# A change to a kernel

A Trainium2 kernel in raw Bass. Each change is traced through the code before it is run; then its result is given, and at the end why.

## The inputs

From the reference program:

~~~python
kernel_name = 'mk_metaformer_d1_conv_nchw512_r4_78ee2f'
~~~

The reference program's inputs, by name, type and shape:

~~~text
x: float32 [8, 128, 32, 32]
L0_conv_wq: float32 [128, 128]
L0_conv_bq: float32 [128]
L0_conv_wk: float32 [128, 128]
L0_conv_bk: float32 [128]
L0_conv_wv: float32 [128, 128]
L0_conv_bv: float32 [128]
L0_conv_wo: float32 [128, 128]
L0_conv_bo: float32 [128]
L0_ffn_wg: float32 [128, 16]
L0_ffn_w0: float32 [16, 128, 256]
L0_ffn_w1: float32 [16, 128, 256]
L0_ffn_wo: float32 [16, 256, 128]
~~~

## The kernel

This version passes the check below. Parts that the changes do not touch are left out, as marked.

~~~python
from contextlib import ExitStack
import concourse.bass as bass
from concourse import mybir
F32 = mybir.dt.float32
F32R = mybir.dt.float32r
BF16 = mybir.dt.bfloat16
F16 = mybir.dt.float16
I32 = mybir.dt.int32
U32 = mybir.dt.uint32
ALU = mybir.AluOpType
ACT = mybir.ActivationFunctionType
AX = mybir.AxisListType
P = 128
WS = 8
TPC = 4
CHUNK = TPC * P
RING = 8
HALF = RING // 2
LAG = 4
class Ticks:
    def __init__(self):
        self.base, self.count = 0, 0
    def up(self, n=1):
        self.count += n
        return self.base + self.count
    def now(self):
        return self.base + self.count
def emit(nc, x, wq, bq, wk, bk, wv, bv, wo, bo, wg, w0, w1, w2, out):
    B, C, H, W = x.shape
    E, D, M = w0.shape
    assert C == P and D == P and M == 2 * P and H * W % CHUNK == 0
    GROUPS = 2
    NCH = B * H * W // CHUNK // GROUPS
    NT = NCH * TPC
    PAIRS = 2 * NT * P
    TILES = -(-(PAIRS // P + E - 1) // RING) * RING
    ROUNDS = TILES // RING
    MID = NT * P // 2
    assert MID <= 2048
    STEPS = NCH + LAG
    SPB = H * W // CHUNK
    SCALE = float(C) ** -0.5
    LN_C_EPS, LN_T_EPS = 1e-6, 1e-5
    tn_dram = [nc.dram_tensor(f"normed_{g}", (NT * P, D), F32, kind="Internal").ap() for g in range(GROUPS)]
    y_dram = [nc.dram_tensor(f"expert_rows_{g}", (TILES * P, D), F32, kind="Internal").ap() for g in range(GROUPS)]
    with ExitStack() as ctx:
        def sb(name, shape, dt=F32):
            return ctx.enter_context(nc.sbuf_tensor(name, shape, dt))
        def sem(name):
            return ctx.enter_context(nc.semaphore(name))
        ident = sb("ident", [P, P])
        ones_row = sb("ones_row", [1, P])
        ones_f = sb("ones_f", [P, P])
# ... lines 54 to 63 left out
        raw = sb("raw", [P, 4, P])
        wqT = sb("wqT", [P, P])
        wkT = sb("wkT", [P, P])
        woT = sb("woT", [P, P])
        wvo = sb("wvo", [P, P])
        bcols = sb("bcols", [P, 3])
        bo_row = sb("bo_row", [1, P])
        bv_b = sb("bv_b", [P, P])
        bvo = sb("bvo", [P, P])
        wg_sb = sb("wg_sb", [P, E])
        w01 = sb("w01", [P, E, 2 * M])
        w_hi = sb("w_hi", [P, E, 2 * M], F32R)
        w_lo = w01[:, :, :].bitcast(F32R)
# ... lines 77 to 84 left out
        mv = sb("mv", [P, 2, TPC, 2])
# ... lines 86 to 88 left out
        rs = sb("rs", [P, 2, TPC])
        nb = sb("nb", [P, 2, TPC])
        xn = sb("xn", [P, TPC, P])
# ... lines 92 to 98 left out
        pT = sb("pT", [P, CHUNK])
        den = sb("den", [P, TPC])
        tn_sb = sb("tn_sb", [P, TPC, D])
        tnT = sb("tnT", [P, CHUNK])
        best = sb("best", [P, TPC, 8])
        best_i = sb("best_i", [P, TPC, 8], U32)
        dm = sb("dm", [P, NT])
        ex = sb("ex", [P, NT])
        ex1 = sb("ex1", [P, NT])
        oh = sb("oh", [P, 2, NT, E], BF16)
        both = sb("both", [P, NT, E], BF16)
        cnt = q_sb[:, :].rearrange("p (e j) -> p e j", e=E)
        upto = k_sb[:, :].rearrange("p (e j) -> p e j", e=E)
# ... lines 112 to 125 left out
        slot_i = sb("slot_i", [P, GROUPS, NT, 2], I32)
# ... lines 127 to 134 left out
        xg = sb("xg", [P, RING, D])
        x_hi = sb("x_hi", [P, 2, P], F32R)
        x_lo = sb("x_lo", [P, 2, P], F32R)
        sil = xn[:, :, :].rearrange("p (a k) d -> p a (k d)", a=2)
        hid = vo_sb[:, :, :].rearrange("p (a k) d -> p a (k d)", a=2)
        hT = pT[:, :].rearrange("p (a m) -> p a m", a=2)
        cidx = sb("cidx", [P, 2, 2, 2], I32)
        yg = xg[:, :, :].rearrange("p (j k) d -> p j k d", k=2)
        o1 = sb("o1", [P, TPC, D])
        o2 = sb("o2", [P, TPC, D])
        bank = [ctx.enter_context(nc.psum_tensor(f"bank{n}", [P, CHUNK], F32)) for n in range(8)]
        XT, XNT, Q, K, VO, S, PT, Y = bank
        OT, TNT = XT, PT
        LG = Y[:, 0:TPC * E]
        DN = S[:, 0:TPC]
        def by_tile(b):
            return b[:, :].rearrange("p (j n) -> p j n", j=TPC)
        w_in = sem("w_in"); e_in = sem("e_in"); e_hi = sem("e_hi"); e_lo = sem("e_lo"); x_in = [sem(f"x_in{n}") for n in range(GROUPS + 2)]
        pool_c = sem("pool_c"); vec = sem("vec")
        wt_ps = sem("wt_ps"); wt_sb = sem("wt_sb"); wvo_ps = sem("wvo_ps"); wvo_sb = sem("wvo_sb")
        xw_ok = sem("xw_ok")
        xt_ps = sem("xt_ps"); x_ok = sem("x_ok");
        stats = sem("stats"); xn_ok = sem("xn_ok")
        xnt_ps = sem("xnt_ps"); xnt_ok = sem("xnt_ok")
        q_ps = sem("q_ps"); k_ps = sem("k_ps"); vo_ps = sem("vo_ps"); qk_ok = sem("qk_ok"); vo_ok = sem("vo_ok")
        s_ps = sem("s_ps"); sc_ok = sem("sc_ok"); p_ok = sem("p_ok")
        pt_ps = sem("pt_ps"); pt_ok = sem("pt_ok")
        dn_ps = sem("dn_ps"); y_ps = sem("y_ps"); den_ok = sem("den_ok"); t_ok = sem("t_ok");
        tn_ok = sem("tn_ok"); tn_out = sem("tn_out");
        tnt_ps = sem("tnt_ps"); tnt_ok = sem("tnt_ok")
        lg_ps = sem("lg_ps"); lg_ok = sem("lg_ok")
        both_ok = sem("both_ok"); rank_ps = sem("rank_ps"); cnt_ok = sem("cnt_ok"); dm_ok = sem("dm_ok")
        ex_ok = sem("ex_ok"); exp_ok = sem("exp_ok"); src_ok = sem("src_ok")
        sel_ok = sem("sel_ok"); sel_used = sem("sel_used")
        gidx_ok = sem("gidx_ok"); xg_in = [sem(f"xg_in{u}") for u in range(RING)]
        xgt_ps = sem("xgt_ps"); xgt_ok = sem("xgt_ok"); xlo_ok = sem("xlo_ok")
        h_ps = sem("h_ps"); sil_ok = sem("sil_ok"); hid_ok = sem("hid_ok")
        ht_ps = sem("ht_ps"); ht_ok = sem("ht_ok"); ye_ps = sem("ye_ps"); ye_ok = sem("ye_ok")
        y_out = sem("y_out")
        cidx_ok = sem("cidx_ok"); yg_in = [sem(f"yg_in{j}") for j in range(TPC)]
        o_ok = sem("o_ok"); ot_ps = sem("ot_ps"); ot_half = sem("ot_half"); ot_ok = sem("ot_ok"); o_out = sem("o_out")
        NCONST = 14
        block = ctx.enter_context(nc.Block())
        def wait_apart(eng, *waits):
            waits = [(s, v if isinstance(v, int) else eng.to_reg(v)) for s, v in waits]
            eng.wait_ge(pool_c, NCONST)
            for s, v in waits:
                eng.wait_ge(s, v)
        def wait_past(eng, s, v):
            if not (isinstance(v, int) and v <= 0):
                eng.wait_ge(s, v)
        def by_window(a):
            return a.rearrange("c a (s h w k) -> c (a s) w h k", h=WS, w=W // WS, k=WS)
        def conv_steps(eng, g, step, ticks=None):
            def at(i, k):
                return k <= i < NCH + k
            lo = LAG if g > 0 or ticks is not None else LAG + 1
            for i in range(STEPS):
                if i < lo or i >= NCH - 1:
                    step(i, g * NCH + i, [at(i, k) for k in range(LAG + 1)], g > 0 and at(i, 1), g > 0 and at(i, 2))
                elif i == lo:
                    looped(eng, lo, NCH - 1, lambda i: step(i, g * NCH + i, [True] * (LAG + 1), g > 0, g > 0), ticks)
        def ahead(i, live):
            return live[0] and not (isinstance(i, int) and i == NCH - 1)
        def looped(eng, lo, hi, body, ticks=None):
            if ticks is None:
                with eng.Fori(lo, hi) as i:
                    body(i)
                return
            ticks.base, ticks.count = ticks.now(), 0
            start = ticks.base
            body(lo)
            per = ticks.count
            with eng.Fori(lo + 1, hi) as i:
                ticks.base, ticks.count = (i - lo) * per + start, 0
                body(i)
                assert ticks.count == per
            ticks.base, ticks.count = start + per * (hi - lo), 0
        @block.sync
        def _(sp):
            x_v = x.rearrange("b c (s h) w -> c b s (h w)", s=SPB)
            x_s = x_sb[:, :, :].rearrange("c (b s) t -> c b s t", s=SPB)
            out_v = out.rearrange("b c (s h) w -> c b s (h w)", s=SPB)
            sp.dma_start(x_s[:, 0, 0, :], x_v[:, 0, 0, :]).then_inc(x_in[0], 16)
            for n, w in enumerate((wq, wk, wo, wv)):
                sp.dma_start(raw[:, n, :], w).then_inc(w_in, 16)
            sp.dma_start(bo_row[:, :], bo.rearrange("(a c) -> a c", a=1)).then_inc(w_in, 16)
            for n, b in enumerate((bq, bk, bv)):
                sp.dma_start(bcols[:, n:n + 1], b.rearrange("(c a) -> c a", a=1)).then_inc(w_in, 16)
            sp.dma_start(x_s[:, 0, 1:SPB, :], x_v[:, 0, 1:SPB, :]).then_inc(x_in[1], 16)
            sp.dma_start(wg_sb[:, :], wg).then_inc(w_in, 16)
            half = B // GROUPS
            sp.dma_start(x_s[:, 1:half, :, :].rearrange("c b s t -> c b (s t)"),
                         x_v[:, 1:half, :, :].rearrange("c b s t -> c b (s t)")).then_inc(x_in[2], 16)
            for g in range(1, GROUPS):
                sp.dma_start(x_s[:, g * half:(g + 1) * half, :, :].rearrange("c b s t -> c b (s t)"),
                             x_v[:, g * half:(g + 1) * half, :, :].rearrange("c b s t -> c b (s t)")
                             ).then_inc(x_in[g + 2], 16)
            sp.dma_start(w01[:, :, 0:M], w0.rearrange("e d m -> d e m")).then_inc(e_in, 16)
            sp.dma_start(w01[:, :, M:2 * M], w1.rearrange("e d m -> d e m")).then_inc(e_in, 16)
            for k in range(2):
                sp.dma_start(w2_sb[:, :, k * D:(k + 1) * D],
                             w2[:, k * P:(k + 1) * P, :].rearrange("e m d -> m e d")).then_inc(e_in, 16)
            def tn_store(g, n):
                sp.wait_ge(tn_ok, n + 1)
                rows = tn_dram[g].rearrange("(n j p) d -> p n j d", p=P, j=TPC)
                sp.dma_start(rows[:, bass.ds(n - g * NCH, 1), :, :], tn_sb[:, :, :].unsqueeze(1)).then_inc(tn_out, 16)
            def out_store(n):
                wait_apart(sp, (ot_ok, n + 1))
                dst = out.rearrange("b c (s h) w -> c b s (h w)", s=SPB)
                sp.dma_start(dst[:, bass.ds(n // SPB, 1), bass.ds(n % SPB, 1), :],
                             x_sb[:, bass.ds(n, 1), :].unsqueeze(1)).then_inc(o_out, 16)
            def step(g):
                def run(i, n, live, back, turn):
                    if turn:
                        out_store(n - NCH - 2)
                    if live[3]:
                        tn_store(g, n - 3)
                return run
            def y_store(g, r, half):
                n = (g * ROUNDS + r) * 2 + half
                sp.wait_ge(ye_ok, (n + 1) * HALF)
                rows = y_dram[g].rearrange("(r a u p) d -> p r a u d", p=P, a=2, u=HALF)
                sp.dma_start(rows[:, bass.ds(r, 1), half, :, :], ys[:, half:half + 1, :, :]).then_inc(y_out, 16)
                wait_apart(sp, (y_out, (n + 1) * 16))
            def y_round(g):
                def run(r):
                    y_store(g, r, 0)
                    y_store(g, r, 1)
                return run
            for g in range(GROUPS):
                conv_steps(sp, g, step(g))
                looped(sp, 0, ROUNDS, y_round(g))
            looped(sp, (GROUPS - 1) * NCH, GROUPS * NCH, out_store)
            sp.wait_ge(tn_out, GROUPS * NCH * 16)
            sp.wait_ge(y_out, GROUPS * ROUNDS * 32)
            sp.wait_ge(o_out, GROUPS * NCH * 16)
        @block.gpsimd
        def _(pool):
            made = Ticks()
            def make(ins):
                ins.then_inc(pool_c, 1)
                made.up()
            def count(dst, pattern, base_=0, per_partition=0):
                make(pool.iota(dst, pattern, base=base_, channel_multiplier=per_partition,
                               allow_small_or_imprecise_dtypes=True))
# ... lines 281 to 302 left out
            count(iota_te[:, :, :], [[1, TILES], [0, E]])
            def gather_half(g, r, half, opening=False):
                n = g * ROUNDS + r
                us = range(half * HALF, (half + 1) * HALF)
                if not opening:
                    for u in us:
                        pool.wait_ge(xg_in[u], n * 16)
                pool.tensor_copy(gidx[:, half, :], src_i[:, bass.ds(r * RING + half * HALF, HALF)]).then_inc(gidx_ok, 1)
                for u in us:
                    free = [] if opening else [(xgt_ps, (n - 1) * RING + u + 1)]
                    wait_apart(pool, (gidx_ok, n * 2 + half + 1), *free)
                    pool.indirect_dma_start(
                        out=xg[:, u, :], out_offset=None, in_=tn_dram[g],
                        in_offset=bass.IndirectOffsetOnAxis(ap=gidx[:, half, u % HALF:u % HALF + 1], axis=0)
                    ).then_inc(xg_in[u], 16)
            def gather_round(g):
                def run(r, opening=False):
                    gather_half(g, r, 0, opening)
                    gather_half(g, r, 1, opening)
                return run
            def gather_back(g):
                def run(i, opening=False):
                    n = g * NCH + i
                    for half in range(2):
                        js = range(half * 2, half * 2 + 2)
                        if not opening:
                            for j in js:
                                pool.wait_ge(yg_in[j], n * 32)
                        pool.tensor_copy(cidx[:, half, :, :],
                                         slot_i[:, g, bass.ds(i * TPC + half * 2, 2), :]).then_inc(cidx_ok, 1)
                        free = [] if opening else [(o_ok, (n - 1) * 2 + half + 1)]
                        wait_apart(pool, (cidx_ok, n * 2 + half + 1), *free)
                        for j in js:
                            for k in range(2):
                                pool.indirect_dma_start(
                                    out=yg[:, j, k, :], out_offset=None, in_=y_dram[g],
                                    in_offset=bass.IndirectOffsetOnAxis(ap=cidx[:, half, j % 2, k:k + 1], axis=0)
                                ).then_inc(yg_in[j], 16)
                return run
            pool.wait_ge(e_in, 4 * 16)
            pool.tensor_copy(w_hi[:, :, :], w01[:, :, :]).then_inc(e_hi, 1)
            pool.wait_ge(e_hi, 1)
            pool.tensor_tensor(w_lo, w01[:, :, :], w_hi[:, :, :].bitcast(F32), ALU.subtract).then_inc(e_lo, 1)
            for g in range(GROUPS):
                pool.wait_ge(src_ok, g + 1)
                pool.wait_ge(tn_out, (g + 1) * NCH * 16)
                gather_round(g)(0, opening=(g == 0))
                looped(pool, 1, ROUNDS, gather_round(g))
                pool.wait_ge(y_out, (g + 1) * ROUNDS * 32)
                gather_back(g)(0, opening=(g == 0))
                looped(pool, 1, NCH, gather_back(g))
        @block.tensor
        def _(pe):
            def transposes(dst, srcs, ready):
                for j, s in enumerate(srcs):
                    mm = pe.transpose(dst[:, j * P:(j + 1) * P], s, ident[:, :])
                mm.then_inc(ready, 1)
            tiles = [slice(j * P, (j + 1) * P) for j in range(TPC)]
            pe.wait_ge(pool_c, NCONST)
            pe.wait_ge(w_in, 9 * 16)
            transposes(Q, [raw[:, n, :] for n in range(3)], wt_ps)
            pe.wait_ge(wt_sb, 2)
            pe.matmul(K[:, 0:P], raw[:, 3, :], woT[:, :], start=True, stop=True)
            pe.matmul(K[:, P:2 * P], bv_b[:, :], woT[:, :], start=True, stop=False)
            pe.matmul(K[:, P:2 * P], ones_row[:, :], bo_row[:, :], start=False, stop=True).then_inc(wvo_ps, 1)
            pe.wait_ge(wvo_sb, 4)
            def step(g):
                def run(i, n, live, back, turn):
                    if live[1]:
                        pe.wait_ge(xn_ok, n)
                        wait_past(pe, xnt_ok, n - 1)
                        transposes(XNT, [xn[:, j, :] for j in range(TPC)], xnt_ps)
                    if live[4]:
                        pe.wait_ge(tnt_ok, n - 3)
                        pe.wait_ge(t_ok, n - 2 if live[3] else (g + 1) * NCH)
                        wait_past(pe, lg_ok, n - 4)
                        for j, t in enumerate(tiles):
                            mm = pe.matmul(LG[:, j * E:(j + 1) * E], tnT[:, t], wg_sb[:, :], start=True, stop=True)
                        mm.then_inc(lg_ps, 1)
                    if live[1]:
                        pe.wait_ge(xnt_ok, n)
                        wait_past(pe, qk_ok, 2 * (n - 1))
                        pe.matmul(Q[:, :], wqT[:, :], xnT[:, :], start=True, stop=True).then_inc(q_ps, 1)
                    if live[2]:
                        pe.wait_ge(p_ok, n - 1)
                        wait_past(pe, tnt_ok, n - 3)
                        transposes(PT, [prob[:, j, :] for j in range(TPC)], pt_ps)
                    if live[1]:
                        pe.matmul(K[:, :], wkT[:, :], xnT[:, :], start=True, stop=True).then_inc(k_ps, 1)
                    if turn:
                        pe.wait_ge(x_ok, n + 1 if live[0] else (g + 1) * NCH)
                        turn_back(n - NCH - 2)
                    if live[2]:
                        pe.wait_ge(pt_ok, n - 1)
                        for j, t in enumerate(tiles):
                            mm = pe.matmul(DN[:, j:j + 1], pT[:, t], ones_f[:, 0:1], start=True, stop=True)
                        mm.then_inc(dn_ps, 1)
                        pe.wait_ge(vo_ok, n - 1)
                        wait_past(pe, lg_ok, n - 3)
                        for j, t in enumerate(tiles):
                            mm = pe.matmul(Y[:, t], pT[:, t], vo_sb[:, j, :], start=True, stop=True)
                        mm.then_inc(y_ps, 1)
                    if live[1]:
                        wait_past(pe, vo_ok, n - 1)
                        for t in tiles:
                            mm = pe.matmul(VO[:, t], xnT[:, t], wvo[:, :], start=True, stop=True)
                        mm.then_inc(vo_ps, 1)
                    if live[1]:
                        pe.wait_ge(qk_ok, 2 * n)
                        wait_past(pe, den_ok, n - 1)
                        for t in tiles:
                            mm = pe.matmul(S[:, t], q_sb[:, t], k_sb[:, t], start=True, stop=True)
                        mm.then_inc(s_ps, 1)
                    if ahead(i, live):
                        pe.wait_ge(x_ok, n + 1)
                        if g > 0:
                            wait_past(pe, ot_ok, (g - 1) * NCH + i - 1)
                        token_rows(n + 1)
                    if live[3]:
                        pe.wait_ge(tn_ok, n - 2)
                        pe.wait_ge(pt_ok, n - 1 if live[2] else (g + 1) * NCH)
                        transposes(TNT, [tn_sb[:, j, :] for j in range(TPC)], tnt_ps)
                return run
            def token_rows(n):
                pe.wait_ge(xw_ok, 2 * (n + 1))
                transposes(XT, [xw[:, t] for t in tiles], xt_ps)
            def turn_back(n):
                pe.wait_ge(o_ok, 2 * (n + 1))
                transposes(OT, [o2[:, j, :] for j in range(TPC)], ot_ps)
            hi_v = w_hi[:, :, :].rearrange("p e n -> p (e n)")
            lo_v = w_lo.rearrange("p e n -> p (e n)")
            w2_v = w2_sb[:, :, :].rearrange("p e n -> p (e n)")
            expert_of = [pe.alloc_register(f"expert_of_tile{u}_{k}") for u in range(RING) for k in range(2)]
            def load_experts(r, half):
                pe.load(expert_of[half * RING:(half + 1) * RING],
                        exp_at[0:1, bass.ds(r * RING + half * HALF, HALF), :].rearrange("p u k -> p (u k)"))
            def expert(u, k):
                return pe.snap(expert_of[u % RING * 2 + k], min_val=0, max_val=(E - 1) * 2 * M // (k + 1))
            def expert_round(g, r, start=False, end=False):
                n0 = (g * ROUNDS + r) * RING
                def turn_x(u):
                    n = n0 + u
                    pe.wait_ge(xg_in[u % RING], (g * ROUNDS + r + u // RING + 1) * 16)
                    wait_past(pe, xlo_ok, n - 1)
                    pe.transpose(bank[u % 2][:, 0:P], xg[:, u % RING, :], ident[:, :]).then_inc(xgt_ps, 1)
                def hidden(u, at):
                    n = n0 + u
                    pe.wait_ge(xgt_ok, n + 1)
                    wait_past(pe, hid_ok, n - 1)
                    h, x, w = bank[2 + u % 2][:, :], u % 2, bass.ds(at, 2 * M)
                    pe.matmul(h, x_hi[:, x, :], hi_v[:, w], start=True, stop=False)
                    pe.matmul(h, x_hi[:, x, :], lo_v[:, w], start=False, stop=False)
                    pe.wait_ge(xlo_ok, n + 1)
                    pe.matmul(h, x_lo[:, x, :], hi_v[:, w], start=False, stop=True).then_inc(h_ps, 1)
                def turn_h(u):
                    n = n0 + u
                    pe.wait_ge(hid_ok, n + 1)
                    wait_past(pe, ht_ok, n - 1)
                    pe.transpose(bank[4 + u % 2][:, 0:P], hid[:, u % 2, 0:P], ident[:, :])
                    pe.transpose(bank[4 + u % 2][:, P:M], hid[:, u % 2, P:M], ident[:, :]).then_inc(ht_ps, 1)
                def down(u, at):
                    n = n0 + u
                    pe.wait_ge(ht_ok, n + 1)
                    wait_past(pe, ye_ok, n - 1)
                    pe.matmul(bank[6 + u % 2][:, 0:D], hT[:, u % 2, 0:P], w2_v[:, bass.ds(at, D)],
                              start=True, stop=False)
                    pe.matmul(bank[6 + u % 2][:, 0:D], hT[:, u % 2, P:M], w2_v[:, D:][:, bass.ds(at, D)],
                              start=False, stop=True).then_inc(ye_ps, 1)
                if start:
                    load_experts(r, 0)
                    turn_x(0)
                for u in range(RING):
                    if not (end and u == RING - 1):
                        turn_x(u + 1)
                    hidden(u, expert(u, 0))
                    if u == 2:
                        load_experts(r, 1)
                    if u == HALF + 2 and not end:
                        load_experts(r + 1, 0)
                    if not (start and u < 2):
                        down(u - 2, expert(u - 2, 1))
                    if not (start and u < 1):
                        turn_h(u - 1)
                if end:
                    down(RING - 2, expert(RING - 2, 1))
                    turn_h(RING - 1)
                    down(RING - 1, expert(RING - 1, 1))
# ... lines 490 to 498 left out
                def pick(i, b, first_=False, last=False):
                    pe.wait_ge(sel_ok, g * NT // 2 + i + 1)
                    for j in range(2):
                        for k in range(2):
                            mm = pe.matmul(K[:, 0:TILES], sel_p[:, b, j, k, :], sel_t[:, b, j, k, :],
                                           start=(first_ and j == k == 0), stop=(last and j == k == 1))
                    mm.then_inc(sel_used, 1)
                def picks(i2):
                    pick(i2 * 2, 0)
                    pick(i2 * 2 + 1, 1)
# ... lines 509 to 523 left out
            def last_turn(n):
                pe.wait_ge(ot_ok, n)
                turn_back(n)
            looped(pe, (GROUPS - 1) * NCH, GROUPS * NCH, last_turn)
        @block.scalar
        def _(act):
            def out_copy(n):
                act.wait_ge(ot_ps, n + 1)
                dst = by_window(x_sb[:, bass.ds(n, 1), :])
                src = OT[:, :].rearrange("c (s w h k) -> c s w h k", s=CHUNK // W // WS, h=WS, k=WS)
                act.copy(dst[:, 0, :, :, :], src[:, 0, :, :, :]).then_inc(ot_half, 1)
                act.copy(dst[:, 1, :, :, :], src[:, 1, :, :, :]).then_inc(ot_ok, 1)
            def window_order(n):
                src = by_window(x_sb[:, bass.ds(n, 1), :])
                dst = xw[:, :].rearrange("c (s w h k) -> c s w h k", w=W // WS, h=WS, k=WS)
                for s in range(2):
                    act.copy(dst[:, s, :, :, :], src[:, s, :, :, :]).then_inc(xw_ok, 1)
            def x_rows(n):
                act.wait_ge(xt_ps, n + 1)
                act.copy(t_sb[:, bass.ds(n * TPC, TPC), :], by_tile(XT)).then_inc(x_ok, 1)
            def step(g):
                def run(i, n, live, back, turn):
                    if live[1]:
                        act.wait_ge(xnt_ps, n)
                        wait_past(act, vo_ps, n - 1)
                        act.copy(xnT[:, :], XNT[:, :]).then_inc(xnt_ok, 1)
                    if live[0]:
                        x_rows(n)
                    if live[2]:
                        act.wait_ge(sc_ok, n - 1)
                        wait_past(act, pt_ps, n - 2)
                        h = P // 2
                        act.activation(prob[0:h, :, 0:h], sc[0:h, :, :], ACT.Exp, scale=SCALE)
                        act.activation(prob[h:P, :, h:P], sc[h:P, :, :], ACT.Exp, scale=SCALE).then_inc(p_ok, 1)
                    if live[1]:
                        act.wait_ge(q_ps, n)
                        wait_past(act, s_ps, n - 1)
                        act.activation(q_sb[:, :], Q[:, :], ACT.Identity, bias=bcols[:, 0:1]).then_inc(qk_ok, 1)
                    if live[2]:
                        act.wait_ge(pt_ps, n - 1)
                        wait_past(act, y_ps, n - 2)
                        act.copy(pT[:, :], PT[:, :]).then_inc(pt_ok, 1)
                    if live[1]:
                        act.wait_ge(k_ps, n)
                        act.activation(k_sb[:, :], K[:, :], ACT.Identity, bias=bcols[:, 1:2]).then_inc(qk_ok, 1)
                    if turn:
                        out_copy(n - NCH - 2)
                    if ahead(i, live):
                        act.wait_ge(xt_ps, n + 1)
                        window_order(n + 1)
                    if live[3]:
                        m = n - 3
                        used = [] if isinstance(m, int) and m == 0 else [(tnt_ps, m), (tn_out, m * 16)]
                        wait_apart(act, (stats, g * (STEPS - 1) + i + 1), *used)
                        normed(tn_sb, m, 1).then_inc(tn_ok, 1)
                    if live[0]:
                        used = [] if isinstance(n, int) and n == 0 else [(xnt_ps, n)]
                        wait_apart(act, (stats, g * (STEPS - 1) + i + 1), *used)
                        normed(xn, n, 0).then_inc(xn_ok, 1)
                    if live[3]:
                        act.wait_ge(tnt_ps, n - 2)
                        wait_past(act, lg_ps, n - 3)
                        act.copy(tnT[:, :], TNT[:, :]).then_inc(tnt_ok, 1)
                return run
            def normed(dst, n, k):
                for j in range(TPC):
                    rows = t_sb[:, bass.ds(n * TPC + j, 1), :].rearrange("p a d -> p (a d)")
                    ins = act.activation(dst[:, j, :], rows, ACT.Identity, bias=nb[:, k, j:j + 1],
                                         scale=rs[:, k, j:j + 1])
                return ins
            def x_copy(n0, u):
                n = n0 + u
                act.wait_ge(xgt_ps, n + 1)
                wait_past(act, h_ps, n - 1)
                act.copy(x_hi[:, u % 2, :], bank[u % 2][:, 0:P]).then_inc(xgt_ok, 1)
            def silu(n0, u):
                n = n0 + u
                act.wait_ge(h_ps, n + 1)
                wait_past(act, hid_ok, n - 1)
                act.activation(sil[:, u % 2, :], bank[2 + u % 2][:, 0:M], ACT.Silu).then_inc(sil_ok, 1)
            def expert_round(g, r, start=False, end=False):
                n0 = (g * ROUNDS + r) * RING
                if start:
                    x_copy(n0, 0)
                for u in range(RING):
                    if not (end and u == RING - 1):
                        x_copy(n0, u + 1)
                    silu(n0, u)
            act.wait_ge(x_in[0], 16)
            window_order(0)
            for q in x_in[1:3]:
                act.wait_ge(q, 16)
            for g in range(GROUPS):
                if g > 0:
                    act.wait_ge(x_in[g + 2], 16)
                    window_order(g * NCH)
                conv_steps(act, g, step(g))
                act.wait_ge(dm_ok, g + 1)
                act.activation(ex[:, :], dm[:, :], ACT.Exp).then_inc(ex_ok, 1)
                act.wait_ge(rank_ps, g + 1)
                act.copy(cnt[:, :, :].rearrange("p e j -> p j e"),
                         K[:, :].rearrange("p (j e) -> p j e", e=E)).then_inc(cnt_ok, 1)
                expert_round(g, 0, start=True)
                looped(act, 1, ROUNDS - 1, lambda r: expert_round(g, r))
                expert_round(g, ROUNDS - 1, end=True)
            looped(act, (GROUPS - 1) * NCH, GROUPS * NCH, out_copy)
        @block.vector
        def _(dve):
            tick = Ticks()
            def then(ins):
                ins.then_inc(vec, 1)
                tick.up()
            def settled():
                dve.wait_ge(vec, tick.now())
            def chain(ins):
                then(ins)
                settled()
            dve.wait_ge(pool_c, NCONST)
            then(dve.memset(prob[:, :, :], 0.0))
            dve.wait_ge(w_in, 9 * 16)
            dve.tensor_copy(bv_b[:, :], bcols[:, 2:3].to_broadcast([P, P])).then_inc(wt_sb, 1)
            dve.wait_ge(wt_ps, 1)
            dve.tensor_copy(woT[:, :], Q[:, 2 * P:3 * P]).then_inc(wt_sb, 1)
            dve.tensor_copy(wqT[:, :], Q[:, 0:P]).then_inc(wvo_sb, 1)
            dve.tensor_copy(wkT[:, :], Q[:, P:2 * P]).then_inc(wvo_sb, 1)
            dve.wait_ge(wvo_ps, 1)
            dve.tensor_copy(wvo[:, :], K[:, 0:P]).then_inc(wvo_sb, 1)
            dve.tensor_copy(bvo[:, :], K[:, P:2 * P]).then_inc(wvo_sb, 1)
            dve.wait_ge(wvo_sb, 4)
            settled()
            def moments(rows, k):
                for j in range(TPC):
                    then(dve.bn_stats(st[:, k, j, :], rows[j]))
            def aggregate(ks):
                wait_apart(dve, (vec, tick.now()))
                for k in ks:
                    for j in range(TPC):
                        then(dve.bn_aggr(mv[:, k, j, :], st[:, k, j, :]))
            def largest(j):
                then(dve.max(best[:, j, :], LG[:, j * E:(j + 1) * E]))
            def places(j):
                ins = dve.max_index(best_i[:, j, :], best[:, j, :], LG[:, j * E:(j + 1) * E])
                if j < TPC - 1:
                    then(ins)
                else:
                    ins.then_inc(lg_ok, 1)
            def keep(i, dst, src):
                then(dve.tensor_copy(dst[:, bass.ds(i * TPC, TPC), :], src[:, :, 0:2]))
            def roots(k, ranked):
                done_ = 0
                def link(ins):
                    nonlocal done_
                    then(ins)
                    mine = tick.now()
                    if ranked is not None:
                        if done_ < TPC:
                            largest(done_)
                        elif done_ < 2 * TPC:
                            places(done_ - TPC)
                        elif done_ == 2 * TPC:
                            keep(ranked, top_v, best)
                    done_ += 1
                    dve.wait_ge(vec, mine)
                link(dve.tensor_tensor(var[:, k, :], mv[:, k, :, 1], eps[:, k, :], ALU.add))
                link(dve.tensor_scalar(bits[:, k, :], var[:, k, :].bitcast(I32), 1, None, ALU.logical_shift_right))
                link(dve.tensor_scalar(rs[:, k, :].bitcast(I32), bits[:, k, :], -1.0, float(0x5f3759df),
                                       ALU.mult, ALU.add))
                for _ in range(3):
                    link(dve.tensor_tensor(sq[:, k, :], rs[:, k, :], rs[:, k, :], ALU.mult))
                    link(dve.scalar_tensor_tensor(out=sq[:, k, :], in0=sq[:, k, :], scalar=-0.5, in1=var[:, k, :],
                                                  op0=ALU.mult, op1=ALU.mult))
                    link(dve.scalar_tensor_tensor(out=rs[:, k, :], in0=sq[:, k, :], scalar=1.5, in1=rs[:, k, :],
                                                  op0=ALU.add, op1=ALU.mult))
                dve.scalar_tensor_tensor(out=nb[:, k, :], in0=mv[:, k, :, 0], scalar=-1.0, in1=rs[:, k, :],
                                         op0=ALU.mult, op1=ALU.mult).then_inc(stats, 1)
            def token_rows(n, j):
                return t_sb[:, bass.ds(n * TPC + j, 1), :].rearrange("p a d -> p (a d)")
            def combine(n, half):
                js = (half * 2, half * 2 + 1)
                for j in js:
                    dve.wait_ge(yg_in[j], (n + 1) * 32)
                for j in js:
                    then(dve.scalar_tensor_tensor(out=o1[:, j, :], in0=yg[:, j, 0, :],
                                                  scalar=gate[:, 0, bass.ds(n * TPC + j, 1)],
                                                  in1=token_rows(n, j), op0=ALU.mult, op1=ALU.add))
                settled()
                wait_past(dve, ot_ps, n)
                for j in js:
                    ins = dve.scalar_tensor_tensor(out=o2[:, j, :], in0=yg[:, j, 1, :],
                                                   scalar=gate[:, 1, bass.ds(n * TPC + j, 1)],
                                                   in1=o1[:, j, :], op0=ALU.mult, op1=ALU.add)
                    if j == js[0]:
                        then(ins)
                ins.then_inc(o_ok, 1)
            def step(g):
                def run(i, n, live, back, turn):
                    if live[2]:
                        dve.wait_ge(s_ps, n - 1)
                        h = P // 2
                        sv = by_tile(S)
                        then(dve.tensor_reduce(smax[0:h, :], sv[0:h, :, 0:h], AX.X, ALU.max))
                        then(dve.tensor_reduce(smax[h:P, :], sv[h:P, :, h:P], AX.X, ALU.max))
                        reduced = tick.now()
# ... lines 727 to 734 left out
                        dve.tensor_tensor(sc[h:P, :, :], sv[h:P, :, h:P],
                                          smax[h:P, :].unsqueeze(2).to_broadcast([h, TPC, h]),
                                          ALU.subtract).then_inc(sc_ok, 1)
                    if live[0]:
                        wait_apart(dve, (x_ok, n + 1))
                        moments([token_rows(n, j) for j in range(TPC)], 0)
                    if live[0] or live[3]:
                        aggregate(([0] if live[0] else []) + ([1] if live[3] else []))
                        settled()
                        wait_past(dve, xn_ok, n if live[0] else (g + 1) * NCH)
                        if live[3]:
                            wait_past(dve, tn_ok, n - 3)
                        if live[4]:
                            dve.wait_ge(lg_ps, n - 3)
                        roots(slice(0 if live[0] else 1, 2 if live[3] else 1), i - 4 if live[4] else None)
                    elif live[4]:
                        dve.wait_ge(lg_ps, n - 3)
                        for j in range(TPC):
# ... lines 753 to 758 left out
                        dve.wait_ge(lg_ok, n - 3)
                        settled()
                        keep(i - 4, top_e, best_i)
                    if live[2]:
                        dve.wait_ge(dn_ps, n - 1)
                        dve.reciprocal(den[:, :], DN).then_inc(den_ok, 1)
                    if back:
                        combine(n - NCH - 1, 0)
                    if live[2]:
                        m = n - 2
                        dve.wait_ge(y_ps, m + 1)
                        dve.wait_ge(den_ok, m + 1)
                        rows = [token_rows(m, j) for j in range(TPC)]
                        for j in range(TPC):
# ... lines 773 to 775 left out
                            if j < TPC - 1:
                                then(ins)
                        ins.then_inc(t_ok, 1)
                        wait_apart(dve, (t_ok, m + 1), (vec, tick.now()))
                        moments(rows, 1)
# ... lines 781 to 783 left out
            def tile_cols(j):
                return slice(j * P, (j + 1) * P)
# ... lines 786 to 841 left out
                def pick_two(i2):
                    pick_rows(i2 * 2, 0)
                    pick_rows(i2 * 2 + 1, 1)
# ... lines 845 to 855 left out
                def product(n0, u):
                    n = n0 + u
                    dve.wait_ge(sil_ok, n + 1)
                    wait_past(dve, ht_ps, n - 1)
                    dve.tensor_tensor(hid[:, u % 2, :], sil[:, u % 2, :], bank[2 + u % 2][:, M:2 * M],
                                      ALU.mult).then_inc(hid_ok, 1)
                def y_copy(n0, round_, u):
                    n = n0 + u
                    dve.wait_ge(ye_ps, n + 1)
                    half = (u // HALF) % 2
                    if u % HALF == 0:
                        wait_past(dve, y_out, ((round_ - 1) * 2 + half + 1) * 16)
                    dve.tensor_copy(ys[:, half, u % HALF, :], bank[6 + u % 2][:, 0:D]).then_inc(ye_ok, 1)
                def ht_copy(n0, u):
                    n = n0 + u
                    dve.wait_ge(ht_ps, n + 1)
                    wait_past(dve, ye_ps, n - 1)
                    dve.tensor_copy(hT[:, u % 2, :], bank[4 + u % 2][:, 0:M]).then_inc(ht_ok, 1)
                def x_rest(n0, u):
                    n = n0 + u
                    dve.wait_ge(xgt_ok, n + 1)
                    wait_past(dve, h_ps, n - 1)
                    dve.tensor_tensor(x_lo[:, u % 2, :], bank[u % 2][:, 0:P], x_hi[:, u % 2, :].bitcast(F32),
                                      ALU.subtract).then_inc(xlo_ok, 1)
# ... lines 880 to 904 left out
            def last_rows(n):
                combine(n, 0)
                combine(n, 1)
            looped(dve, (GROUPS - 1) * NCH, GROUPS * NCH, last_rows, tick)
_INS = ["x", "L0_conv_wq", "L0_conv_bq", "L0_conv_wk", "L0_conv_bk", "L0_conv_wv", "L0_conv_bv",
        "L0_conv_wo", "L0_conv_bo", "L0_ffn_wg", "L0_ffn_w0", "L0_ffn_w1", "L0_ffn_wo"]
def kernel(**inputs):
# ... lines 912 to 917 left out
    for name in _INS:
        a = _np.ascontiguousarray(inputs[name])
        arrays[f"in_{name}"] = a
        args.append(nc.dram_tensor(f"in_{name}", a.shape, _mybir.dt.from_np(a.dtype), kind="ExternalInput").ap())
    shape = inputs["x"].shape
    out = nc.dram_tensor("out_0", shape, _mybir.dt.from_np(_np.dtype("float32")), kind="ExternalOutput").ap()
# ... lines 924 to 927 left out
~~~

## The check

Each version is built for the chip and then run in the instruction-level simulator with its race detector on. The run must end, and the outputs must be finite and agree with the reference within bounds. A version can fail by a data race, a semaphore race, a deadlock, NaN or inf, wrong values, a read of memory that it has not written, or a refusal by the build. The simulator fills memory that was never written with NaN and refuses most reads of bytes that still belong to an earlier tile.

## Change 1, to the kernel above

~~~diff
--- before.py
+++ after.py
@@ -16,6 +16,7 @@
 CHUNK = TPC * P
 RING = 8
 HALF = RING // 2
+TN_ACT = 2
 LAG = 4
 class Ticks:
     def __init__(self):
@@ -102,6 +103,7 @@
         tnT = sb("tnT", [P, CHUNK])
         best = sb("best", [P, TPC, 8])
         best_i = sb("best_i", [P, TPC, 8], U32)
+        ahead_of = sb("ahead_of", [P, 1])
         dm = sb("dm", [P, NT])
         ex = sb("ex", [P, NT])
         ex1 = sb("ex1", [P, NT])
@@ -138,7 +140,7 @@
         sil = xn[:, :, :].rearrange("p (a k) d -> p a (k d)", a=2)
         hid = vo_sb[:, :, :].rearrange("p (a k) d -> p a (k d)", a=2)
         hT = pT[:, :].rearrange("p (a m) -> p a m", a=2)
-        cidx = sb("cidx", [P, 2, 2, 2], I32)
+        cidx = sb("cidx", [P, 2, TPC, 2], I32)
         yg = xg[:, :, :].rearrange("p (j k) d -> p j k d", k=2)
         o1 = sb("o1", [P, TPC, D])
         o2 = sb("o2", [P, TPC, D])
@@ -160,11 +162,11 @@
         s_ps = sem("s_ps"); sc_ok = sem("sc_ok"); p_ok = sem("p_ok")
         pt_ps = sem("pt_ps"); pt_ok = sem("pt_ok")
         dn_ps = sem("dn_ps"); y_ps = sem("y_ps"); den_ok = sem("den_ok"); t_ok = sem("t_ok");
-        tn_ok = sem("tn_ok"); tn_out = sem("tn_out");
+        tn_act = sem("tn_act"); tn_ok = sem("tn_ok"); tn_out = sem("tn_out");
         tnt_ps = sem("tnt_ps"); tnt_ok = sem("tnt_ok")
         lg_ps = sem("lg_ps"); lg_ok = sem("lg_ok")
         both_ok = sem("both_ok"); rank_ps = sem("rank_ps"); cnt_ok = sem("cnt_ok"); dm_ok = sem("dm_ok")
-        ex_ok = sem("ex_ok"); exp_ok = sem("exp_ok"); src_ok = sem("src_ok")
+        ex_ok = sem("ex_ok"); silu_in = sem("silu_in"); exp_ok = sem("exp_ok"); src_ok = sem("src_ok")
         sel_ok = sem("sel_ok"); sel_used = sem("sel_used")
         gidx_ok = sem("gidx_ok"); xg_in = [sem(f"xg_in{u}") for u in range(RING)]
         xgt_ps = sem("xgt_ps"); xgt_ok = sem("xgt_ok"); xlo_ok = sem("xlo_ok")
@@ -236,6 +238,7 @@
                 sp.dma_start(w2_sb[:, :, k * D:(k + 1) * D],
                              w2[:, k * P:(k + 1) * P, :].rearrange("e m d -> m e d")).then_inc(e_in, 16)
             def tn_store(g, n):
+                sp.wait_ge(tn_act, n + 1)
                 sp.wait_ge(tn_ok, n + 1)
                 rows = tn_dram[g].rearrange("(n j p) d -> p n j d", p=P, j=TPC)
                 sp.dma_start(rows[:, bass.ds(n - g * NCH, 1), :, :], tn_sb[:, :, :].unsqueeze(1)).then_inc(tn_out, 16)
@@ -320,37 +323,39 @@
                     gather_half(g, r, 0, opening)
                     gather_half(g, r, 1, opening)
                 return run
-            def gather_back(g):
-                def run(i, opening=False):
-                    n = g * NCH + i
-                    for half in range(2):
-                        js = range(half * 2, half * 2 + 2)
-                        if not opening:
-                            for j in js:
-                                pool.wait_ge(yg_in[j], n * 32)
-                        pool.tensor_copy(cidx[:, half, :, :],
-                                         slot_i[:, g, bass.ds(i * TPC + half * 2, 2), :]).then_inc(cidx_ok, 1)
-                        free = [] if opening else [(o_ok, (n - 1) * 2 + half + 1)]
-                        wait_apart(pool, (cidx_ok, n * 2 + half + 1), *free)
-                        for j in js:
-                            for k in range(2):
-                                pool.indirect_dma_start(
-                                    out=yg[:, j, k, :], out_offset=None, in_=y_dram[g],
-                                    in_offset=bass.IndirectOffsetOnAxis(ap=cidx[:, half, j % 2, k:k + 1], axis=0)
-                                ).then_inc(yg_in[j], 16)
+            def back_slots(g, i, b):
+                n = g * NCH + i
+                for j in range(TPC):
+                    wait_past(pool, yg_in[j], (n - 1) * 32)
+                pool.tensor_copy(cidx[:, b, :, :], slot_i[:, g, bass.ds(i * TPC, TPC), :]).then_inc(cidx_ok, 1)
+            def gather_back(g, i, b, more=True):
+                n = g * NCH + i
+                if more:
+                    back_slots(g, i + 1, 1 - b)
+                for half in range(2):
+                    free = [] if isinstance(n, int) and n == 0 else [(o_ok, (n - 1) * 2 + half + 1)]
+                    wait_apart(pool, (cidx_ok, n + 1), *free)
+                    for j in (half * 2, half * 2 + 1):
+                        for k in range(2):
+                            pool.indirect_dma_start(
+                                out=yg[:, j, k, :], out_offset=None, in_=y_dram[g],
+                                in_offset=bass.IndirectOffsetOnAxis(ap=cidx[:, b, j, k:k + 1], axis=0)
+                            ).then_inc(yg_in[j], 16)
+            def gather_back_two(g):
+                def run(i2, last=False):
+                    gather_back(g, i2 * 2, 0)
+                    gather_back(g, i2 * 2 + 1, 1, more=not last)
                 return run
-            pool.wait_ge(e_in, 4 * 16)
-            pool.tensor_copy(w_hi[:, :, :], w01[:, :, :]).then_inc(e_hi, 1)
-            pool.wait_ge(e_hi, 1)
-            pool.tensor_tensor(w_lo, w01[:, :, :], w_hi[:, :, :].bitcast(F32), ALU.subtract).then_inc(e_lo, 1)
             for g in range(GROUPS):
                 pool.wait_ge(src_ok, g + 1)
                 pool.wait_ge(tn_out, (g + 1) * NCH * 16)
                 gather_round(g)(0, opening=(g == 0))
                 looped(pool, 1, ROUNDS, gather_round(g))
                 pool.wait_ge(y_out, (g + 1) * ROUNDS * 32)
-                gather_back(g)(0, opening=(g == 0))
-                looped(pool, 1, NCH, gather_back(g))
+                back_slots(g, 0, 0)
+                gather_back_two(g)(0)
+                looped(pool, 1, NCH // 2 - 1, gather_back_two(g))
+                gather_back_two(g)(NCH // 2 - 1, last=True)
         @block.tensor
         def _(pe):
             def transposes(dst, srcs, ready):
@@ -359,15 +364,18 @@
                 mm.then_inc(ready, 1)
             tiles = [slice(j * P, (j + 1) * P) for j in range(TPC)]
             pe.wait_ge(pool_c, NCONST)
-            pe.wait_ge(w_in, 9 * 16)
-            transposes(Q, [raw[:, n, :] for n in range(3)], wt_ps)
-            pe.wait_ge(wt_sb, 2)
-            pe.matmul(K[:, 0:P], raw[:, 3, :], woT[:, :], start=True, stop=True)
-            pe.matmul(K[:, P:2 * P], bv_b[:, :], woT[:, :], start=True, stop=False)
-            pe.matmul(K[:, P:2 * P], ones_row[:, :], bo_row[:, :], start=False, stop=True).then_inc(wvo_ps, 1)
-            pe.wait_ge(wvo_sb, 4)
+            def weights():
+                pe.wait_ge(w_in, 9 * 16)
+                transposes(Q, [raw[:, n, :] for n in range(3)], wt_ps)
+                pe.wait_ge(wt_sb, 2)
+                pe.matmul(K[:, 0:P], raw[:, 3, :], woT[:, :], start=True, stop=True)
+                pe.matmul(K[:, P:2 * P], bv_b[:, :], woT[:, :], start=True, stop=False)
+                pe.matmul(K[:, P:2 * P], ones_row[:, :], bo_row[:, :], start=False, stop=True).then_inc(wvo_ps, 1)
+                pe.wait_ge(wvo_sb, 4)
             def step(g):
                 def run(i, n, live, back, turn):
+                    if g == 0 and isinstance(i, int) and i == 1:
+                        weights()
                     if live[1]:
                         pe.wait_ge(xn_ok, n)
                         wait_past(pe, xnt_ok, n - 1)
@@ -419,6 +427,7 @@
                             wait_past(pe, ot_ok, (g - 1) * NCH + i - 1)
                         token_rows(n + 1)
                     if live[3]:
+                        pe.wait_ge(tn_act, n - 2)
                         pe.wait_ge(tn_ok, n - 2)
                         pe.wait_ge(pt_ok, n - 1 if live[2] else (g + 1) * NCH)
                         transposes(TNT, [tn_sb[:, j, :] for j in range(TPC)], tnt_ps)
@@ -569,24 +578,26 @@
                     if turn:
                         out_copy(n - NCH - 2)
                     if ahead(i, live):
+                        if g == 0 and isinstance(i, int) and i < 2:
+                            act.wait_ge(x_in[i + 1], 16)
                         act.wait_ge(xt_ps, n + 1)
                         window_order(n + 1)
                     if live[3]:
                         m = n - 3
                         used = [] if isinstance(m, int) and m == 0 else [(tnt_ps, m), (tn_out, m * 16)]
                         wait_apart(act, (stats, g * (STEPS - 1) + i + 1), *used)
-                        normed(tn_sb, m, 1).then_inc(tn_ok, 1)
+                        normed(tn_sb, m, 1, TN_ACT).then_inc(tn_act, 1)
                     if live[0]:
                         used = [] if isinstance(n, int) and n == 0 else [(xnt_ps, n)]
                         wait_apart(act, (stats, g * (STEPS - 1) + i + 1), *used)
-                        normed(xn, n, 0).then_inc(xn_ok, 1)
+                        normed(xn, n, 0, TPC).then_inc(xn_ok, 1)
                     if live[3]:
                         act.wait_ge(tnt_ps, n - 2)
                         wait_past(act, lg_ps, n - 3)
                         act.copy(tnT[:, :], TNT[:, :]).then_inc(tnt_ok, 1)
                 return run
-            def normed(dst, n, k):
-                for j in range(TPC):
+            def normed(dst, n, k, tiles):
+                for j in range(tiles):
                     rows = t_sb[:, bass.ds(n * TPC + j, 1), :].rearrange("p a d -> p (a d)")
                     ins = act.activation(dst[:, j, :], rows, ACT.Identity, bias=nb[:, k, j:j + 1],
                                          scale=rs[:, k, j:j + 1])
@@ -611,8 +622,6 @@
                     silu(n0, u)
             act.wait_ge(x_in[0], 16)
             window_order(0)
-            for q in x_in[1:3]:
-                act.wait_ge(q, 16)
             for g in range(GROUPS):
                 if g > 0:
                     act.wait_ge(x_in[g + 2], 16)
@@ -623,6 +632,8 @@
                 act.wait_ge(rank_ps, g + 1)
                 act.copy(cnt[:, :, :].rearrange("p e j -> p j e"),
                          K[:, :].rearrange("p (j e) -> p j e", e=E)).then_inc(cnt_ok, 1)
+                act.activation(ahead_of[:, :], ones_f[:, 0:1], ACT.Silu).then_inc(silu_in, 1)
+                act.wait_ge(silu_in, g + 1)
                 expert_round(g, 0, start=True)
                 looped(act, 1, ROUNDS - 1, lambda r: expert_round(g, r))
                 expert_round(g, ROUNDS - 1, end=True)
@@ -640,17 +651,18 @@
                 settled()
             dve.wait_ge(pool_c, NCONST)
             then(dve.memset(prob[:, :, :], 0.0))
-            dve.wait_ge(w_in, 9 * 16)
-            dve.tensor_copy(bv_b[:, :], bcols[:, 2:3].to_broadcast([P, P])).then_inc(wt_sb, 1)
-            dve.wait_ge(wt_ps, 1)
-            dve.tensor_copy(woT[:, :], Q[:, 2 * P:3 * P]).then_inc(wt_sb, 1)
-            dve.tensor_copy(wqT[:, :], Q[:, 0:P]).then_inc(wvo_sb, 1)
-            dve.tensor_copy(wkT[:, :], Q[:, P:2 * P]).then_inc(wvo_sb, 1)
-            dve.wait_ge(wvo_ps, 1)
-            dve.tensor_copy(wvo[:, :], K[:, 0:P]).then_inc(wvo_sb, 1)
-            dve.tensor_copy(bvo[:, :], K[:, P:2 * P]).then_inc(wvo_sb, 1)
-            dve.wait_ge(wvo_sb, 4)
-            settled()
+            def weights():
+                dve.wait_ge(w_in, 9 * 16)
+                dve.tensor_copy(bv_b[:, :], bcols[:, 2:3].to_broadcast([P, P])).then_inc(wt_sb, 1)
+                dve.wait_ge(wt_ps, 1)
+                dve.tensor_copy(woT[:, :], Q[:, 2 * P:3 * P]).then_inc(wt_sb, 1)
+                dve.tensor_copy(wqT[:, :], Q[:, 0:P]).then_inc(wvo_sb, 1)
+                dve.tensor_copy(wkT[:, :], Q[:, P:2 * P]).then_inc(wvo_sb, 1)
+                dve.wait_ge(wvo_ps, 1)
+                dve.tensor_copy(wvo[:, :], K[:, 0:P]).then_inc(wvo_sb, 1)
+                dve.tensor_copy(bvo[:, :], K[:, P:2 * P]).then_inc(wvo_sb, 1)
+                dve.wait_ge(wvo_sb, 4)
+                settled()
             def moments(rows, k):
                 for j in range(TPC):
                     then(dve.bn_stats(st[:, k, j, :], rows[j]))
@@ -717,6 +729,8 @@
                 ins.then_inc(o_ok, 1)
             def step(g):
                 def run(i, n, live, back, turn):
+                    if g == 0 and isinstance(i, int) and i == 1:
+                        weights()
                     if live[2]:
                         dve.wait_ge(s_ps, n - 1)
                         h = P // 2
@@ -743,7 +757,7 @@
                         settled()
                         wait_past(dve, xn_ok, n if live[0] else (g + 1) * NCH)
                         if live[3]:
-                            wait_past(dve, tn_ok, n - 3)
+                            wait_past(dve, tn_act, n - 3)
                         if live[4]:
                             dve.wait_ge(lg_ps, n - 3)
                         roots(slice(0 if live[0] else 1, 2 if live[3] else 1), i - 4 if live[4] else None)
@@ -762,6 +776,16 @@
                     if live[2]:
                         dve.wait_ge(dn_ps, n - 1)
                         dve.reciprocal(den[:, :], DN).then_inc(den_ok, 1)
+                    if live[3]:
+                        m = n - 3
+                        wait_past(dve, tnt_ps, m)
+                        wait_past(dve, tn_out, m * 16)
+                        for j in range(TN_ACT, TPC):
+                            ins = dve.tensor_scalar(tn_sb[:, j, :], token_rows(m, j), mv[:, 1, j, 0:1],
+                                                    rs[:, 1, j:j + 1], ALU.subtract, ALU.mult)
+                            if j < TPC - 1:
+                                then(ins)
+                        ins.then_inc(tn_ok, 1)
                     if back:
                         combine(n - NCH - 1, 0)
                     if live[2]:
~~~

### Trace

1. The diff, hunk by hunk.
   - `TN_ACT = 2` is a new constant.
   - `ahead_of` `[P, 1]` is a new SBUF tensor.
   - `cidx` grows from `[P,2,2,2]` to `[P,2,TPC,2]`.
   - Semaphores `tn_act` and `silu_in` are new.
   - `tn_store` waits on `tn_act` as well as `tn_ok`.
   - Pool: `gather_back` is rewritten with `back_slots` and `gather_back_two`. The four lines that wait on `e_in`, write `w_hi` and `w_lo`, and increment `e_hi` and `e_lo` go away.
   - PE: the weight preparation becomes `weights()`, called at g=0, i=1. The TNT transposes wait on `tn_act` too.
   - ACT: the `x_in` waits move into the steps, `normed` takes a tile count, and a dummy Silu runs before the experts.
   - DVE: `weights()` moves to i=1, the root guard is `tn_act`, and tiles 2 and 3 of `tn_sb` are written by `tensor_scalar`.

2. `x_in` on ACT. The lines `for q in x_in[1:3]` are replaced by `act.wait_ge(x_in[i + 1], 16)` for i<2. `window_order` indexes s over 2, so `CHUNK // W // WS` is 2 and W is 32. At i=0 chunk 1 is read after `x_in[1]`, which carries chunks 1 to SPB-1. At i=1 chunk 2 is read after `x_in[2]`, which carries images 1 to half-1. With SPB=2 (H=32) both are covered, and group 1 keeps `act.wait_ge(x_in[g + 2], 16)`. For that shape this closes.

3. The moved weights. Is `wqT` or `bcols` used before it exists? The first Q matmul is in `live[1]`, at i=1, and follows `weights()` on PE, which ends in `pe.wait_ge(wvo_sb, 4)`. DVE provides the four increments at its own i=1. In step 0 neither engine waits for the weights: DVE needs `x_ok` 1 and gives `stats` 1, and PE needs `x_ok` 1 and `xw_ok` 4. ACT reads `bcols` only after `q_ps` 1, which follows PE's wait for `w_in` 144. `lo` is 5 for PE and 4 for DVE, so i=1 is an unrolled int on both. The memset of `prob` is covered by `settled()` inside DVE's `weights()`, before `sc_ok` 1 lets ACT write there. Closed.

4. The split of `tn_sb`. First trip, n=3, m=0: ACT writes tiles 0 and 1 and increments `tn_act`; DVE writes tiles 2 and 3 and increments `tn_ok`. The two write disjoint columns.
   - Old readers: for m=1 DVE waits `tnt_ps` 1 and `tn_out` 16; for m=5, 5 and 80.
   - New readers: the store and the TNT transposes wait for both semaphores at m+1.
   - Operands: `rs` is settled by the last `link`, since `dve.wait_ge(vec, mine)` follows each link, and `mv` by `settled()` after `aggregate`. Both are `[P,1]` pointer scalars of fp32, and the sharing rule on their dtype holds.
   - `rs` and `nb` are rewritten after `tn_act` n-3, which covers ACT's readers. DVE's own readers precede the rewrite, and the `settled()` after `aggregate` waits for later `vec` increments of DVE before it.

5. Could that wait cycle? At step i DVE waits for `tnt_ps` m, given at the end of PE's step i-1. DVE already waited for `dn_ps` of step i, which PE issues later than that. PE's TNT of step i needs DVE's `tn_ok`, given before DVE waits for `y_ps`. PE has already issued Y by then. ACT's `tnT` copy comes last in its step. The tick count is constant over looped trips: one extra `then`, for j=2. Closed.

6. The Pool gathers. `back_slots(g, i+1, 1-b)` at n=i+1 waits `yg_in[j]` ≥ i·32. Gathers 0 to i-1 are then complete and nothing later has been issued, so no other increment can meet the wait.
   - n=0: the slots are written to buffer 0, `cidx_ok` 1. Gather 0 first copies the slots of n=1, then waits `cidx_ok` 1.
   - n=5, buffer 1: slots 6 go to buffer 0, last read by gather 4, whose completion is 160 = 5·32.
   - Last: `more=not last` skips the copy. In group 1, `back_slots(1,0,0)` asks (NCH-1)·32, which was already met for gather NCH-1 to pass its `o_ok` waits.
   - `cidx[:, b, j, k:k+1]` stays inside `[2,TPC,2]`. Closed.

7. The dummy Silu reads `ones_f`, ordered for ACT by earlier `wait_apart` calls on `pool_c`. It writes `ahead_of`, which nobody reads, and waits `silu_in` g+1. No hazard is found.

8. The removed Pool block. The old lines were:
   `pool.tensor_copy(w_hi[:, :, :], w01[:, :, :]).then_inc(e_hi, 1)`
   `pool.tensor_tensor(w_lo, w01[:, :, :], w_hi...bitcast(F32), ALU.subtract).then_inc(e_lo, 1)`.
   Who writes `w_hi` now? The diff's added lines contain no `w_hi`, `w_lo`, `e_hi` or `e_lo`. The printed parts hold no other writer either. Nor could the unchanged, unseen lines sensibly hold a second split: `w_lo` is `w01` itself in place, so after one split a second would compute `w_hi` from residuals, or race with the first.

9. The consumer remains. `hidden(u, at)` does `pe.matmul(h, x_hi[:, x, :], hi_v[:, w], ...)`, then reads `lo_v` and `hi_v` again, where `hi_v` is `w_hi`. PE reaches these in every expert round of both groups.

10. Which form does the failure take? `e_lo` is still declared, and in the printed passing code only Pool increments it. No printed PE line waits on it; the lines ahead of the expert rounds on PE (490 to 498 and 509 to 523) are left out. In the passing version PE's reads of `w_hi` and `w_lo` had to be ordered after the Pool writes. The Trainium skill's GPSIMD page says consecutive Pool instructions are no barrier between its cores; a wait on the producer's semaphore gives that order. The purpose of incrementing `e_lo` is such a wait, and with its only increment gone it stays at 0 and is never met.

11. If that wait stands before the rounds, PE stops there. `xgt_ps` and `h_ps` then do not advance, ACT stops in `x_copy` or `silu`, DVE stops at `ye_ps` or `sil_ok`, SP at `ye_ok`, and Pool at its gather reuse wait. If PE had no such wait, the first `hi_v` read would take bytes of `w_hi` never written, which the simulator fills with NaN. Both branches fail; the first fits the semaphore's existence.

12. Weighing. The conv phase, the new index buffers and the `tn_sb` split close. The missing weight split is certain on every schedule, and nothing found earlier fails first. The forecast is a hang: the waiter on `e_lo` or `e_hi` in the expert phase of group 0 waits for an increment that no engine makes. An unwritten read of `w_hi` is the second possibility, because the waiting line itself is not printed.

Verdict before the run: it deadlocks (chance of passing: 3 in 100).

### Result

The version deadlocked.

~~~text
DeadlockException: Deadlock detected!
simulate(): machine quiescent with 11 timeline(s) still parked — deadlock:
  The program has branches, so an instruction said to be still to come may never run.
  Core 0: PE is stuck at I-1625 (EventSemaphore, just before kernel.py:446): e_lo (Sem103) is 0 and must be >= 1. Nothing found on this core adds to it.
  Core 0: SP is stuck at I-8033 (FusedRegOps, just before kernel.py:261): ye_ok (Sem170) is 0 and must be >= 4. DVE I-6086 (TensorCopy, kernel.py:892) would add 1, but comes 12 instructions after I-6065, where DVE is stuck; 47 more instructions would add to it.
  Core 0: PL is stuck at I-385 (RegisterMove, just before kernel.py:317): xgt_ps (Sem161) is 0 and must be >= 1. PE I-1628 (Matmult, kernel.py:456) would add 1, but comes 2 instructions after I-1625, where PE is stuck; 47 more instructions would add to it.
  Core 0: ACT is stuck at I-4339 (TensorCopy, kernel.py:609): xgt_ps (Sem161) is 0 and must be >= 1. PE I-1628 (Matmult, kernel.py:456) would add 1, but co
~~~

## Trying a fix

Steps 8 to 10 found this fault. PE I-1625 waits for `e_lo` (Sem103) to be at least 1 and finds 0; the removed Pool split was its adder. Restoring `w_hi`, `w_lo` and both increments before the gathers supplies it. The message is cut inside its ACT line.

~~~diff
--- before.py
+++ after.py
@@ -347,4 +347,8 @@
                     gather_back(g, i2 * 2 + 1, 1, more=not last)
                 return run
+            pool.wait_ge(e_in, 4 * 16)
+            pool.tensor_copy(w_hi[:, :, :], w01[:, :, :]).then_inc(e_hi, 1)
+            pool.wait_ge(e_hi, 1)
+            pool.tensor_tensor(w_lo, w01[:, :, :], w_hi[:, :, :].bitcast(F32), ALU.subtract).then_inc(e_lo, 1)
             for g in range(GROUPS):
                 pool.wait_ge(src_ok, g + 1)
~~~

Pool splits the weights once, after all four loads, and `e_lo` reaches 1 before PE needs the operands. The in-place subtract waits for the copy through `e_hi`. No tensor or semaphore is added. The hang had hidden the Silu, the two-buffer `cidx` gathers and the group 1 steps; their waits close in the trace, but none had run to its end, so a small risk remains there. Chance of passing: 92 in 100.

The patched version passed the check.

The run confirms that restoring the split cures the fault in the simulator; the patched version was not run on a chip. Only the deletion is taken back. The forecast's "The hang had hidden the Silu" is false for group 0: the dummy Silu and its `silu_in` wait precede `x_copy`, where ACT was stuck. Group 1's Silu was hidden.

## Why change 1 failed

The deciding rule comes from the code and the message: a wait needs an increment that some engine makes. Before the change, Pool's wait for `e_in` ordered the split after the four expert loads, its wait for `e_hi` ordered the in-place residual after the copy, and the increment on the subtract released PE.

A chip would hang too. The Trainium skill's page on debugging hangs names an unsatisfiable semaphore wait as a usual cause of a kernel hang.

The trace in hindsight. Steps 8 to 10 decided it. Step 11 is false for one engine: it has DVE stop at `ye_ps` or `sil_ok`. In `hidden`, PE waits for `xlo_ok` before the matmul that increments `h_ps`, and `sil_ok` and `ye_ps` both follow from `h_ps`. DVE must therefore issue its first `x_rest` before it waits for either, and that `x_rest` waits for `xgt_ok` 1, which ACT, parked on `xgt_ps`, never gives. The message places DVE 12 instructions before the first increment of `ye_ok` and does not show which semaphore it waits for. The verdict does not rest on this.

Step 10 inferred PE's wait from the purpose of the semaphore, since no printed PE line holds it. The message settles that doubt, and with it the two branches of step 11 in favour of the hang. ACT, Pool and SP stopped where step 11 put them.

Steps 2 to 7 closed the other edits. The patched version keeps them and passed, which agrees in the simulator only.

To carry over. When a rewrite of one engine's block also deletes neighbouring lines, list each buffer they wrote and each semaphore they incremented, and find another writer and another increment for every reader and waiter that remains.
